# Expert first-layer matmuls of the last FFN moved from a stacked float32r hi/lo split to fp32 products on 32-row slices of the array

A Trainium2 kernel in raw Bass, reviewed for correctness before it was run.

## The reference

~~~python
import numpy as np
import jax
import jax.numpy as jnp
def _softmax(x, axis=-1):
    return jax.nn.softmax(x, axis=axis)
def _gelu(x):
    return jax.nn.gelu(x, approximate=True)
def _silu(x):
    return jax.nn.silu(x)
def _sigmoid(x):
    return jax.nn.sigmoid(x)
def _layernorm(x, axis=-1, eps=1e-05):
    m = jnp.mean(x, axis=axis, keepdims=True)
    v = jnp.var(x, axis=axis, keepdims=True)
    return (x - m) / jnp.sqrt(v + eps)
def _scatter_add(tgt, idx, src, axis=0):
    return tgt.at[idx].add(src)
def _segment_sum(src, seg, n):
    return jax.ops.segment_sum(src, seg, n)
kernel_name = 'mk_metaformer_d2_conv_nchw1024_r4_f7f9a3'
def setup_inputs(seed: int=0):
    np.random.seed(seed)
    _w = jnp.asarray
    def _rec_inputs():
        import jax
        import jax.numpy as jnp
        _gk = jax.random.key(seed)
        x = -0.0002023 + 1 * jax.random.normal(jax.random.fold_in(_gk, 1), (32, 256, 14, 14), jnp.float32)
        return x
    x = _rec_inputs()
    def _L0_conv_setup():
        import jax, jax.numpy as jnp
        import numpy as np
        EPS = 1e-05
        def _extract3x3(x, stride=1):
            B, C, H, W = x.shape
            xp = jnp.pad(x, ((0, 0), (0, 0), (1, 1), (1, 1)))
            Ho = (H + 2 - 3) // stride + 1
            Wo = (W + 2 - 3) // stride + 1
            pats = [xp[:, :, i:i + (Ho - 1) * stride + 1:stride, j:j + (Wo - 1) * stride + 1:stride] for i in range(3) for j in range(3)]
            return jnp.stack(pats, axis=2).reshape(B, C * 9, Ho, Wo)
        def _amm(patches, centroids, lut, inv_temp):
            B, D, H, W = patches.shape
            ncb, k, sub = centroids.shape
            v = patches.reshape(B, ncb, sub, H * W).transpose(0, 3, 1, 2)
            scores = 2.0 * jnp.einsum('blcs,cks->blck', v, centroids) - jnp.sum(centroids * centroids, -1)[None, None]
            attn = jax.nn.softmax(scores * inv_temp, axis=-1)
            out = jnp.einsum('blck,cko->blo', attn, lut)
            return out.transpose(0, 2, 1).reshape(B, -1, H, W)
        def _bn(x, g, b):
            m = x.mean((0, 2, 3), keepdims=True)
            v = x.var((0, 2, 3), keepdims=True)
            return g[None, :, None, None] * (x - m) * jax.lax.rsqrt(v + EPS) + b[None, :, None, None]
        key = jax.random.key(seed)
        ks = jax.random.split(key, 8)
        B, C, H, W = (32, 256, 14, 14)
        width, out_c, K = (64, 256, 16)
        return {'x': jax.random.normal(ks[0], (B, C, H, W), jnp.float32), 'c1_centroids': jax.random.normal(ks[1], (C // 4, K, 4), jnp.float32), 'c1_lut': jax.random.normal(ks[2], (C // 4, K, width), jnp.float32) * 0.05, 'c1_invt': jnp.ones((), jnp.float32), 'c2_centroids': jax.random.normal(ks[3], (width, K, 9), jnp.float32), 'c2_lut': jax.random.normal(ks[4], (width, K, width), jnp.float32) * 0.05, 'c2_invt': jnp.ones((), jnp.float32), 'c3_centroids': jax.random.normal(ks[5], (width // 4, K, 4), jnp.float32), 'c3_lut': jax.random.normal(ks[6], (width // 4, K, out_c), jnp.float32) * 0.05, 'c3_invt': jnp.ones((), jnp.float32), 'bn1_g': jnp.ones((width,), jnp.float32), 'bn1_b': jnp.zeros((width,), jnp.float32), 'bn2_g': jnp.ones((width,), jnp.float32), 'bn2_b': jnp.zeros((width,), jnp.float32), 'bn3_g': jnp.ones((out_c,), jnp.float32), 'bn3_b': jnp.zeros((out_c,), jnp.float32)}
    _L0_conv_all = _L0_conv_setup()
    _L0_conv_in = {k: v for k, v in _L0_conv_all.items() if k in ('c1_centroids', 'c1_lut', 'c1_invt', 'c2_centroids', 'c2_lut', 'c2_invt', 'c3_centroids', 'c3_lut', 'c3_invt', 'bn1_g', 'bn1_b', 'bn2_g', 'bn2_b', 'bn3_g', 'bn3_b')}
    del _L0_conv_all
    def _L0_ffn_setup():
        import jax, jax.numpy as jnp
        import numpy as np
        TOP_K = 2
        key = jax.random.key(seed)
        k1, k2, k3 = jax.random.split(key, 3)
        B, S, H, E, D = (4, 256, 256, 32, 256)
        x = jax.random.normal(k1, (B, S, H), dtype=jnp.float32)
        router_w = jax.random.normal(k2, (E, H), dtype=jnp.float32) * (1.0 / np.sqrt(H))
        bound = float(np.sqrt(6.0 / ((1.0 + 0.01 ** 2) * H)))
        expert_weights = jax.random.uniform(k3, (E, H, D), dtype=jnp.float32, minval=-bound, maxval=bound)
        return {'x': x, 'router_w': router_w, 'expert_weights': expert_weights}
    _L0_ffn_all = _L0_ffn_setup()
    _L0_ffn_in = {k: v for k, v in _L0_ffn_all.items() if k in ('router_w', 'expert_weights')}
    del _L0_ffn_all
    def _L1_conv_setup():
        import jax, jax.numpy as jnp
        import numpy as np
        key = jax.random.key(seed)
        ks = jax.random.split(key, 7)
        B, C, H, W = (16, 256, 32, 32)
        E, R = (8, 16)
        return {'x': jax.random.normal(ks[0], (B, C, H, W), dtype=jnp.float32), 'W1': jax.random.normal(ks[1], (E, R, C), dtype=jnp.float32) * 0.03, 'b1': jax.random.normal(ks[2], (E, R), dtype=jnp.float32) * 0.01, 'W2': jax.random.normal(ks[3], (E, C, R), dtype=jnp.float32) * 0.03, 'b2': jax.random.normal(ks[4], (E, C), dtype=jnp.float32) * 0.01, 'Wg': jax.random.normal(ks[5], (E, C), dtype=jnp.float32) * 0.03, 'bg': jax.random.normal(ks[6], (E,), dtype=jnp.float32) * 0.01}
    _L1_conv_all = _L1_conv_setup()
    _L1_conv_in = {k: v for k, v in _L1_conv_all.items() if k in ('W1', 'b1', 'W2', 'b2', 'Wg', 'bg')}
    del _L1_conv_all
    def _L1_ffn_setup():
        import jax, jax.numpy as jnp
        import numpy as np
        BS, L, D = (4, 512, 256)
        H, E, K = (8, 16, 2)
        HD = D // H
        I = 1024 // H
        key = jax.random.key(seed)
        ks = jax.random.split(key, 10)
        s = lambda k, shp, fan: jax.random.normal(k, shp, jnp.float32) / np.sqrt(fan)
        return {'x': jax.random.normal(ks[0], (BS, L, D), jnp.float32), 'Wm': s(ks[1], (D, D), D), 'bm': jnp.zeros((D,), jnp.float32), 'expert_emb': jax.random.normal(ks[2], (HD, E), jnp.float32), 'W1': s(ks[3], (E, HD, I), HD), 'b1': jnp.zeros((E, I), jnp.float32), 'W2': s(ks[4], (E, I, HD), I), 'b2': jnp.zeros((E, HD), jnp.float32), 'Wo': s(ks[5], (D, D), D), 'bo': jnp.zeros((D,), jnp.float32)}
    _L1_ffn_all = _L1_ffn_setup()
    _L1_ffn_in = {k: v for k, v in _L1_ffn_all.items() if k in ('Wm', 'bm', 'expert_emb', 'W1', 'b1', 'W2', 'b2', 'Wo', 'bo')}
    del _L1_ffn_all
    return {'x': x, 'L0_conv_c1_centroids': _L0_conv_in['c1_centroids'], 'L0_conv_c1_lut': _L0_conv_in['c1_lut'], 'L0_conv_c1_invt': _L0_conv_in['c1_invt'], 'L0_conv_c2_centroids': _L0_conv_in['c2_centroids'], 'L0_conv_c2_lut': _L0_conv_in['c2_lut'], 'L0_conv_c2_invt': _L0_conv_in['c2_invt'], 'L0_conv_c3_centroids': _L0_conv_in['c3_centroids'], 'L0_conv_c3_lut': _L0_conv_in['c3_lut'], 'L0_conv_c3_invt': _L0_conv_in['c3_invt'], 'L0_conv_bn1_g': _L0_conv_in['bn1_g'], 'L0_conv_bn1_b': _L0_conv_in['bn1_b'], 'L0_conv_bn2_g': _L0_conv_in['bn2_g'], 'L0_conv_bn2_b': _L0_conv_in['bn2_b'], 'L0_conv_bn3_g': _L0_conv_in['bn3_g'], 'L0_conv_bn3_b': _L0_conv_in['bn3_b'], 'L0_ffn_router_w': _L0_ffn_in['router_w'], 'L0_ffn_expert_weights': _L0_ffn_in['expert_weights'], 'L1_conv_W1': _L1_conv_in['W1'], 'L1_conv_b1': _L1_conv_in['b1'], 'L1_conv_W2': _L1_conv_in['W2'], 'L1_conv_b2': _L1_conv_in['b2'], 'L1_conv_Wg': _L1_conv_in['Wg'], 'L1_conv_bg': _L1_conv_in['bg'], 'L1_ffn_Wm': _L1_ffn_in['Wm'], 'L1_ffn_bm': _L1_ffn_in['bm'], 'L1_ffn_expert_emb': _L1_ffn_in['expert_emb'], 'L1_ffn_W1': _L1_ffn_in['W1'], 'L1_ffn_b1': _L1_ffn_in['b1'], 'L1_ffn_W2': _L1_ffn_in['W2'], 'L1_ffn_b2': _L1_ffn_in['b2'], 'L1_ffn_Wo': _L1_ffn_in['Wo'], 'L1_ffn_bo': _L1_ffn_in['bo']}
def reference(x, L0_conv_c1_centroids, L0_conv_c1_lut, L0_conv_c1_invt, L0_conv_c2_centroids, L0_conv_c2_lut, L0_conv_c2_invt, L0_conv_c3_centroids, L0_conv_c3_lut, L0_conv_c3_invt, L0_conv_bn1_g, L0_conv_bn1_b, L0_conv_bn2_g, L0_conv_bn2_b, L0_conv_bn3_g, L0_conv_bn3_b, L0_ffn_router_w, L0_ffn_expert_weights, L1_conv_W1, L1_conv_b1, L1_conv_W2, L1_conv_b2, L1_conv_Wg, L1_conv_bg, L1_ffn_Wm, L1_ffn_bm, L1_ffn_expert_emb, L1_ffn_W1, L1_ffn_b1, L1_ffn_W2, L1_ffn_b2, L1_ffn_Wo, L1_ffn_bo):
    import jax
    import jax.numpy as jnp
    def _L0_conv_ref(x, c1_centroids, c1_lut, c1_invt, c2_centroids, c2_lut, c2_invt, c3_centroids, c3_lut, c3_invt, bn1_g, bn1_b, bn2_g, bn2_b, bn3_g, bn3_b):
        import jax, jax.numpy as jnp
        import numpy as np
        EPS = 1e-05
        def _extract3x3(x, stride=1):
            B, C, H, W = x.shape
            xp = jnp.pad(x, ((0, 0), (0, 0), (1, 1), (1, 1)))
            Ho = (H + 2 - 3) // stride + 1
            Wo = (W + 2 - 3) // stride + 1
            pats = [xp[:, :, i:i + (Ho - 1) * stride + 1:stride, j:j + (Wo - 1) * stride + 1:stride] for i in range(3) for j in range(3)]
            return jnp.stack(pats, axis=2).reshape(B, C * 9, Ho, Wo)
        def _amm(patches, centroids, lut, inv_temp):
            B, D, H, W = patches.shape
            ncb, k, sub = centroids.shape
            v = patches.reshape(B, ncb, sub, H * W).transpose(0, 3, 1, 2)
            scores = 2.0 * jnp.einsum('blcs,cks->blck', v, centroids) - jnp.sum(centroids * centroids, -1)[None, None]
            attn = jax.nn.softmax(scores * inv_temp, axis=-1)
            out = jnp.einsum('blck,cko->blo', attn, lut)
            return out.transpose(0, 2, 1).reshape(B, -1, H, W)
        def _bn(x, g, b):
            m = x.mean((0, 2, 3), keepdims=True)
            v = x.var((0, 2, 3), keepdims=True)
            return g[None, :, None, None] * (x - m) * jax.lax.rsqrt(v + EPS) + b[None, :, None, None]
        identity = x
        out = _amm(x, c1_centroids, c1_lut, c1_invt)
        out = jax.nn.relu(_bn(out, bn1_g, bn1_b))
        out = _amm(_extract3x3(out, 1), c2_centroids, c2_lut, c2_invt)
        out = jax.nn.relu(_bn(out, bn2_g, bn2_b))
        out = _amm(out, c3_centroids, c3_lut, c3_invt)
        out = _bn(out, bn3_g, bn3_b)
        return jax.nn.relu(out + identity)
    def _L0_ffn_ref(x, router_w, expert_weights):
        import jax, jax.numpy as jnp
        import numpy as np
        TOP_K = 2
        B, S, H = x.shape
        E = router_w.shape[0]
        T = B * S
        logits = jnp.einsum('bsh,eh->bse', x, router_w)
        rw = jax.nn.softmax(logits, axis=-1).reshape(T, E)
        x_flat = x.reshape(T, H)
        vals, idx = jax.lax.top_k(rw, TOP_K)
        w_masked = jnp.zeros_like(rw).at[jnp.arange(T)[:, None], idx].set(vals)
        def body(acc, we):
            w_e, W_e = we
            return (acc + x_flat * w_e[:, None] @ W_e, None)
        out_flat, _ = jax.lax.scan(body, jnp.zeros((T, H), dtype=x.dtype), (w_masked.T, expert_weights))
        return out_flat.reshape(B, S, H)
    def _L1_conv_ref(x, W1, b1, W2, b2, Wg, bg):
        import jax, jax.numpy as jnp
        import numpy as np
        y = jnp.mean(x, axis=(2, 3))
        gate = jax.nn.softmax(y @ Wg.T + bg, axis=1)
        h = jax.nn.relu(jnp.einsum('bc,erc->ber', y, W1) + b1)
        s = jnp.einsum('ber,ecr->bec', h, W2) + b2
        scale = jax.nn.sigmoid(jnp.einsum('bec,be->bc', s, gate))
        return x * scale[:, :, None, None]
    def _L1_ffn_ref(x, Wm, bm, expert_emb, W1, b1, W2, b2, Wo, bo):
        import jax, jax.numpy as jnp
        import numpy as np
        BS, L, D = (4, 512, 256)
        H, E, K = (8, 16, 2)
        HD = D // H
        I = 1024 // H
        bs, L_, d = x.shape
        h = x @ Wm + bm
        t = h.reshape(bs * L_ * H, HD)
        logits = t @ expert_emb
        w = jax.nn.softmax(logits, axis=-1)
        topw, topi = jax.lax.top_k(w, K)
        hmid = jax.nn.gelu(jnp.einsum('td,edi->tei', t, W1) + b1, approximate=False)
        eo = jnp.einsum('tei,eio->teo', hmid, W2) + b2
        sel = jnp.take_along_axis(eo, topi[:, :, None], axis=1)
        comb = (sel * topw[:, :, None]).sum(axis=1)
        out = comb.reshape(bs, L_, d)
        return out @ Wo + bo
    def _gn(v, G=32, eps=1e-05):
        B_, C_, H_, W_ = v.shape
        g = v.reshape(B_, G, C_ // G, H_, W_)
        m = jnp.mean(g, axis=(2, 3, 4), keepdims=True)
        s = jnp.var(g, axis=(2, 3, 4), keepdims=True)
        return ((g - m) / jnp.sqrt(s + eps)).reshape(v.shape)
    def _ln_c(v, eps=1e-06):
        m = jnp.mean(v, axis=1, keepdims=True)
        s = jnp.var(v, axis=1, keepdims=True)
        return (v - m) / jnp.sqrt(s + eps)
    def _ln_t(v, eps=1e-05):
        m = jnp.mean(v, axis=-1, keepdims=True)
        s = jnp.var(v, axis=-1, keepdims=True)
        return (v - m) / jnp.sqrt(s + eps)
    def _to_tokens(v):
        B_, C_, H_, W_ = v.shape
        return v.reshape(B_, C_, H_ * W_).transpose(0, 2, 1)
    def _from_tokens(t, like):
        B_, C_, H_, W_ = like.shape
        return t.transpose(0, 2, 1).reshape(B_, C_, H_, W_)
    x = x + _L0_conv_ref(_ln_c(x), L0_conv_c1_centroids, L0_conv_c1_lut, L0_conv_c1_invt, L0_conv_c2_centroids, L0_conv_c2_lut, L0_conv_c2_invt, L0_conv_c3_centroids, L0_conv_c3_lut, L0_conv_c3_invt, L0_conv_bn1_g, L0_conv_bn1_b, L0_conv_bn2_g, L0_conv_bn2_b, L0_conv_bn3_g, L0_conv_bn3_b)
    t = _to_tokens(x)
    t = t + _L0_ffn_ref(_ln_t(t), L0_ffn_router_w, L0_ffn_expert_weights)
    x = _from_tokens(t, x)
    x = x + _L1_conv_ref(_ln_c(x), L1_conv_W1, L1_conv_b1, L1_conv_W2, L1_conv_b2, L1_conv_Wg, L1_conv_bg)
    t = _to_tokens(x)
    t = t + _L1_ffn_ref(_ln_t(t), L1_ffn_Wm, L1_ffn_bm, L1_ffn_expert_emb, L1_ffn_W1, L1_ffn_b1, L1_ffn_W2, L1_ffn_b2, L1_ffn_Wo, L1_ffn_bo)
    x = _from_tokens(t, x)
    return x
_drawn_inputs = setup_inputs
def setup_inputs(seed=0):
    import zlib
    import numpy as np
    out = dict(_drawn_inputs(seed))
    spreads = {'L0_conv_bn1_g': (1.0, 0.2),
     'L0_conv_bn1_b': (0.0, 0.1),
     'L0_conv_bn2_g': (1.0, 0.2),
     'L0_conv_bn2_b': (0.0, 0.1),
     'L0_conv_bn3_g': (1.0, 0.2),
     'L0_conv_bn3_b': (0.0, 0.1),
     'L1_ffn_bm': (0.0, 0.1),
     'L1_ffn_b1': (0.0, 0.314),
     'L1_ffn_b2': (0.0, 0.1),
     'L1_ffn_bo': (0.0, 0.1)}
    factors = {'L1_conv_W1': 43.34,
     'L1_conv_b1': 64.0,
     'L1_conv_W2': 33.655,
     'L1_conv_b2': 64.0,
     'L1_conv_Wg': 64.0,
     'L1_conv_bg': 64.0}
    for name, (base, spread) in spreads.items():
        noise = np.random.default_rng([zlib.crc32(name.encode()), seed]).standard_normal(out[name].shape)
        drawn = base * np.exp(spread * noise) if base else spread * noise
        out[name] = jnp.asarray(drawn.astype(out[name].dtype))
    for name, factor in factors.items():
        out[name] = (out[name] * factor).astype(out[name].dtype)
    return out
~~~

## The kernel before

This version passed the check below.

Parts that the change does not touch are left out, as marked.

~~~python
from contextlib import ExitStack
import concourse.bass as bass
from concourse import mybir
F32 = mybir.dt.float32
F32R = mybir.dt.float32r
U32 = mybir.dt.uint32
ALU = mybir.AluOpType
ACT = mybir.ActivationFunctionType
AX = mybir.AxisListType
B, C, HH = 32, 256, 14
HW = HH * HH
IMGS = 2
CH = IMGS * HW
T = B // IMGS
SUB = 98
NSUB = CH // SUB
PADW = 16
PADHW = PADW * PADW
WID = 64
KC = 16
E0 = 32
NH, NE, HD, HID = 8, 16, 32, 128
NEG = -3.0e38
EPS_LN_C, EPS_LN_T = 1e-6, 1e-5
# ... lines 25 to 46 left out
def build(nc, x, c1T, c2T, c3T, invts, lut1, lut2, lut3, bn1, bn2, bn3, routerT, w_moe,
          se_w1T, se_b1, se_w2T, se_b2, se_wgT, se_bg, wm, bm, emb, w1, b1, w2, b2, wo, bo, out):
    with ExitStack() as ctx:
        def sb(name, shape, dt=F32):
            return ctx.enter_context(nc.sbuf_tensor(name, shape, dt))
        def sem(name):
            return nc.alloc_semaphore(name=name)
# ... lines 54 to 61 left out
        V = sb("V", [128, 2, T, CH])
        BIG = sb("BIG", [128, E0 * 2 * C])
        OUT = BIG[:, 0:2 * T * CH].rearrange("p (h t c) -> p h t c", h=2, t=T)
        YS = sb("YS", [128, T, 2, IMGS])
# ... lines 66 to 100 left out
        psMO = ps_ctx.enter_context(nc.psum_tensor("psMO", [128, 2, 512], F32))
        psN = ps_ctx.enter_context(nc.psum_tensor("psN", [128, 2, 512], F32))
        ps4 = ps_ctx.enter_context(nc.psum_tensor("ps4", [128, 4, 512], F32))
        psM, psO = psMO[:, 0], psMO[:, 1]
        psS, psZ = ps4[:, 0:2], ps4[:, 2:4]
        ROWS = 128
        TILES = -(-2 * B * HW // ROWS) + E0
        TILES += -TILES % 4
        ZQ = 4 * T
        ZF = TILES * ROWS * C // (ZQ * 128)
        xg_d = nc.dram_tensor("xg_d", [TILES * ROWS, C], F32)
        zeros = ex[:].rearrange("p h c -> p (h c)")[:, 0:ZF]
        s_zero, s_zf = sem("s_zero"), sem("s_zf")
        ypad_d = nc.dram_tensor("ypad_d", [WID, B * PADHW + 64], F32)
# ... lines 115 to 216 left out
        class Norm:
# ... lines 218 to 226 left out
            def dve_dev(self, eng, t, src, dst):
                wait_alone(eng, self.mean, t + 1)
                eng.tensor_tensor(dst, src, self.bank[:, 0:CH].unsqueeze(1).to_broadcast([128, 2, CH]),
                                  ALU.subtract).then_inc(self.dev, 1)
            def act_square(self, eng, t, d):
                wait(eng, self.dev, t + 1)
# ... lines 233 to 247 left out
        def bn_coefs(name, halves, P, gb):
            s = sem(f"{name}_bn")
            with nc.Block() as block:
                @block.vector
                def _(eng):
# ... lines 253 to 261 left out
                    eng.wait_ge(s, 5)
                    eng.tensor_tensor(bnb[0:P, 0:halves], g[:, :, 1], bnt[0:P, 0:halves], ALU.subtract).then_inc(s, 1)
                @block.scalar
                def _(eng):
# ... lines 266 to 270 left out
        ROUNDS = ((0, 1, 2, 3), (4, 5, 6, 7))
        HALF = CH // 2
        YA = BIG[:, 7168:7168 + T * HALF].rearrange("p (t c) -> p t c", t=T)
        YB = BIG[:, 2 * T * CH:2 * T * CH + T * HALF].rearrange("p (t c) -> p t c", t=T)
        def amm8(name, first, KP, which, cT, lut, blocks, extent, Y, SR):
            per = 64 // blocks
            with phase() as c2:
                def sb2(n, shape, dt=F32):
                    return c2.enter_context(nc.sbuf_tensor(f"{name}_{n}", shape, dt))
                KR = KP if first else KP + 1
# ... lines 281 to 306 left out
                S = {x: sem(f"{name}_{x}") for x in (
# ... lines 308 to 310 left out
                with nc.Block() as block:
                    @block.sync
                    def _(eng):
# ... lines 314 to 316 left out
                        if not first:
                            eng.wait_ge(S["c"], 1)
                            eng.dma_start(wb_r[KP:KP + 1].rearrange("p b c -> p (b c)").bitcast(F32),
                                          c_hi[0:1].rearrange("p b c -> p (b c)").bitcast(F32)).then_inc(S["row"], 16)
                            eng.wait_ge(S["row"], 16)
                    @block.vector
                    def _(eng):
# ... lines 324 to 337 left out
                        eng.wait_ge(S["c"], 1)
                        eng.tensor_tensor(c_lo, psN[:], c_hi[:].bitcast(F32), ALU.subtract).then_inc(S["c"], 1)
                        eng.wait_ge(S["c"], 2)
                        for q in range(4):
# ... lines 342 to 390 left out
                with nc.Block() as block:
# ... lines 392 to 546 left out
                    def _(eng):
# ... lines 548 to 565 left out
                        for s in range(T + 5):
# ... lines 567 to 569 left out
                            if first and live(n):
                                wait(eng, S["mean"], n + 1)
                                eng.tensor_tensor(V[:, :, n], xs[:, n % 2], psM[:, 0:CH].unsqueeze(1).to_broadcast([128, 2, CH]),
                                                  ALU.subtract).then_inc(S["dev"], 1)
                            if live(f):
                                negmax(f, 1)
# ... lines 576 to 625 left out
        def bn_pairs(name, gb):
            s = sem(f"{name}_bn")
            with nc.Block() as block:
# ... lines 629 to 633 left out
                def _(eng):
# ... lines 635 to 645 left out
                    eng.wait_ge(s, 8)
                    eng.tensor_tensor(bnb[:, 0:1], gb[:, 1:2], bnt[:, 0:1], ALU.subtract).then_inc(s, 1)
                @block.scalar
                def _(eng):
# ... lines 650 to 657 left out
        PQ = 4
        TQ = T // PQ
# ... lines 660 to 685 left out
        with phase() as c2:
            def sb2(n, shape, dt=F32):
                return c2.enter_context(nc.sbuf_tensor(f"c_{n}", shape, dt))
# ... lines 689 to 705 left out
            S = {x: sem(f"c_{x}") for x in (
                "cen", "w", "c", "one", "y", "yr", "nsc", "max", "tr", "nmt", "sc", "exp", "z", "lz", "rec", "bc", "mul", "lut", "out")}
            with nc.Block() as block:
# ... lines 709 to 715 left out
                def _(eng):
# ... lines 717 to 727 left out
                    eng.wait_ge(S["c"], 2)
                    eng.tensor_tensor(c_lo[:], psN[:, 0, 0:256], c_hi[:].bitcast(F32), ALU.subtract).then_inc(S["c"], 1)
                    eng.wait_ge(S["c"], 3)
                    for q in range(4):
# ... lines 732 to 887 left out
        NT = T * NSUB
        yg_d = nc.dram_tensor("yg_d", [TILES * ROWS, C], F32)
        d_ctx = phase()
        def sbd(name, shape, dt=F32):
            return d_ctx.enter_context(nc.sbuf_tensor(name, shape, dt))
        w_moe_s = BIG
        SLOT = sbd("SLOT", [SUB, NT, 2], U32)
        P12 = sbd("P12", [SUB, NT, 2])
        EID = sbd("EID", [1, TILES], U32)
        GC = 2
        NGR = T // GC
        GS = GC * NSUB
        XB = 5
        r_ctx = ExitStack()
        def sbr(name, shape, dt=F32):
            return r_ctx.enter_context(nc.sbuf_tensor(name, shape, dt))
# ... lines 904 to 915 left out
        MK = sbr("MK", [SUB, 2, GS, E0])
        MS = sbr("MS", [SUB, GS, E0], F32R)
        MM = sbr("MM", [SUB, 2, GS, E0])
# ... lines 919 to 930 left out
        D = {k: sem(f"d_{k}") for k in ("w", "set", "const", "pre", "relu", "x1", "mean", "dev", "sqr", "var", "log", "rstd", "nrm",
# ... lines 932 to 944 left out
        with nc.Block() as block:
# ... lines 946 to 963 left out
            def _(eng):
                eng.memset(before[:], 1.0).then_inc(D["set"], 1)
                eng.iota(iota_i[:, 0:E0], pattern=[[-1, E0]], base=E0, channel_multiplier=0)
                eng.iota(iota_i[:, E0:E0 + TILES], pattern=[[1, TILES]], base=0, channel_multiplier=0)
                eng.iota(iota_i[:, E0 + TILES:], pattern=[[0, 1]], base=0, channel_multiplier=1)
                eng.memset(st[:], 0.0)
                eng.memset(owned[:], 0.0).then_inc(D["set"], 1)
                eng.wait_ge(D["set"], 2)
                eng.affine_select(out=before[:], in_=before[:], compare_op=ALU.is_ge, fill=0.0, base=-1,
                                  pattern=[[1, SUB]], channel_multiplier=-1).then_inc(D["set"], 1)
                eng.tensor_copy(rev[:], iota_i[:, 0:E0])
                eng.tensor_copy(tiles_f[:], iota_i[0:E0, E0:E0 + TILES])
                eng.tensor_copy(expert_f[:], iota_i[0:E0, E0 + TILES:])
                eng.wait_ge(D["set"], 3)
                eng.tensor_copy(before_r[:], before[:]).then_inc(D["const"], 1)
                eng.wait_ge(s_zf, ZQ * 16)
# ... lines 980 to 990 left out
            def _(eng):
# ... lines 992 to 1007 left out
                def deviation(t):
                    wait(eng, D["mean"], t + 1)
                    wait(eng, D["lgd"], t - 1)
                    eng.tensor_tensor(vv[:, t % 2], of_chunk(t), psM[:, 0:CH].unsqueeze(1).to_broadcast([128, 2, CH]),
                                      ALU.subtract).then_inc(D["dev"], 1)
                def normalise(t):
                    wait(eng, D["rstd"], t + 1)
# ... lines 1015 to 1018 left out
                def best(g):
                    wait(eng, D["lgd"], GC * (g + 1))
                    wait(eng, D["exp"], g)
                    step(eng.tensor_reduce(mx[:, 0], lgs, AX.X, ALU.max))
                    eng.tensor_tensor(dl[:], lgs, many(0), ALU.subtract).then_inc(D["dl"], 1)
                    eng.wait_ge(D["dl"], g + 1)
                    if g == 0:
# ... lines 1026 to 1052 left out
                def place(g):
                    old, new = st[:, g % 2], st[:, (g + 1) % 2]
                    wait(eng, D["nb"], g + 1)
                    step(eng.tensor_copy(col[:, 3:4], nb_ps))
                    step(eng.tensor_scalar(col[:, 5:6], col[:, 3:4], old[:, 1:2], float(ROWS), ALU.subtract, ALU.mult))
                    step(eng.tensor_tensor(vec[:, 2:3], col[:, 5:6], old[:, 2:3], ALU.subtract))
                    eng.tensor_tensor(rhs_v[:], ident[0:E0, 0:E0].unsqueeze(1).to_broadcast([E0, 3, E0]),
                                      vec[:].unsqueeze(2).to_broadcast([E0, 3, E0]), ALU.mult).then_inc(D["rhsv"], 1)
# ... lines 1061 to 1064 left out
                def slots(g):
                    pos = psP[0:SUB, 0:GS * E0].rearrange("p (s e) -> p s e", e=E0)
                    def row(i):
                        return rows_s[:, i].unsqueeze(1).to_broadcast([SUB, GS, E0])
                    wait(eng, D["rowv"], g + 1)
                    wait(eng, D["rank"], g + 1)
                    step(eng.tensor_tensor(am[:], pos, row(0), ALU.is_ge))
                    step(eng.tensor_tensor(am[:], am[:], row(1), ALU.mult))
                    step(eng.tensor_tensor(am[:], am[:], pos, ALU.add))
                    step(eng.tensor_tensor(MM[:], MK[:], am[:].unsqueeze(1).to_broadcast([SUB, 2, GS, E0]), ALU.mult))
                    step(eng.tensor_reduce(sl[:], MM[:], AX.X, ALU.add))
                    part = slice(g * GS, (g + 1) * GS)
                    eng.tensor_copy(SLOT[:, part].rearrange("p s j -> p j s"), sl[:]).then_inc(D["slot"], 1)
                def shares(g):
                    part = slice(g * GS, (g + 1) * GS)
                    wait(eng, D["exp"], g + 1)
                    wait(eng, D["e2"], g + 1)
# ... lines 1082 to 1116 left out
            def _(eng):
# ... lines 1118 to 1135 left out
                for s in range(T + GC + 1):
# ... lines 1137 to 1146 left out
                    if placing and g >= 0:
                        wait(eng, D["rows"], g + 1)
                        eng.activation(rows_s[:].rearrange("p i e -> p (i e)"), rows_ps, ACT.Copy).then_inc(D["rowv"], 1)
                    if s + 1 < T:
# ... lines 1151 to 1161 left out
            def _(eng):
# ... lines 1163 to 1174 left out
                def turn(f, half):
# ... lines 1176 to 1180 left out
                    for k in (2 * half, 2 * half + 1):
                        cols = slice(k * SUB, (k + 1) * SUB)
                        for h in range(2):
                            m = eng.transpose(ps4[0:SUB, 2 * (f % 2) + k // 2, (k % 2) * C + h * 128:(k % 2) * C + h * 128 + 128],
# ... lines 1185 to 1202 left out
                def ranks(g):
# ... lines 1204 to 1210 left out
                    eng.matmul(rows_ps, ones_f[0:E0, 0:SUB], rhs_v[:, 1:3].rearrange("p i e -> p (i e)"),
                               start=True, stop=True).then_inc(D["rows"], 1)
                eng.wait_ge(D["w"], 16)
                for s in range(T + GC + 1):
# ... lines 1215 to 1235 left out
        X = {k: sem(f"x_{k}") for k in ("tr", "ev", "mm", "y")}
        x_ld = [sem(f"x_ld{u}") for u in range(2)]
        x_st = [sem(f"x_st{u}") for u in range(2)]
        PAIRS = TILES // 2
# ... lines 1240 to 1290 left out
        H = {k: sem(f"h_{k}") for k in ("w", "set", "scl", "w0", "y", "tr", "x2", "mean1", "dev1", "sq1", "var1", "log1", "rstd1", "n1",
                                        "ys", "gate", "max", "gexp", "hid", "div", "gtr", "gt", "bc", "mul", "w2", "sgx", "sig", "x3",
                                        "mean2", "dev2", "sq2", "var2", "log2", "rstd2", "n2", "lin", "hs", "lgd", "mx", "dl", "exp")}
        GB = 3
# ... lines 1295 to 1297 left out
        hs_d = nc.dram_tensor("hs_d", [C, T * CH], F32)
        wt_d = nc.dram_tensor("wt_d", [NE, -(-(T * CH) // 256), NH, 256], F32)
        ex_d = nc.dram_tensor("ex_d", [T, SUB, NSUB * NH * NE], F32)
        HE = NH * NE
        SE_E = 8
        SC = sbd("SC", [128, T, 2, IMGS])
# ... lines 1304 to 1317 left out
        bm_s = sbd("bm_s", [128, 2])
        embd = sbd("embd", [128, 4, NE])
        dlf = sbd("dlf", [SUB, NSUB * NH, NE])
        exf = sbd("exf", [SUB, 2, NSUB * NH, NE])
        mxf = sbd("mxf", [SUB, NSUB * NH])
        hs = BIG[:, 2 * T * CH:2 * T * CH + 4 * CH].rearrange("p (u h c) -> p u h c", u=2, h=2)
        sq2, rs2 = ex, at[:, 0]
        psL, psE = ps4[0:SUB, 2], ps4[:, 3]
        gate_ps, hid_ps, gt_ps, bc_ps = psE[0:IMGS, 0:SE_E], psE[:, 16:16 + IMGS], psE[0:SE_E, 32:32 + IMGS], psE[:, 48:48 + IMGS]
        sg_ps = psM[:, 448:448 + 2 * IMGS]
        def live(c):
            return 0 <= c < T
        def both(row):
            return row.unsqueeze(1).to_broadcast([128, 2, CH])
        with nc.Block() as block:
            @block.sync
            def _(eng):
                for dst, src in ((w1t[:], se_w1T.rearrange("(h p) e -> p h e", p=128)), (wgt[:], se_wgT.rearrange("(h p) e -> p h e", p=128)),
                                 (w2t[:], se_w2T), (b1t[:], se_b1), (b2t[:], se_b2), (bgt[:], se_bg),
                                 (wm_s[:], wm.rearrange("(h p) e -> p h e", p=128)), (bm_s[:], bm)):
                    eng.dma_start(dst, src).then_inc(H["w"], 16)
                eng.wait_ge(H["set"], 1)
                for q in range(4):
                    eng.dma_start(embd[32 * q:32 * q + 32, q], emb).then_inc(H["w"], 16)
# ... lines 1342 to 1350 left out
            def _(eng):
                eng.memset(embd[:], 0.0).then_inc(H["set"], 1)
                for c in range(T):
                    wait(eng, H["w0"], c - GB + 1)
# ... lines 1355 to 1360 left out
            def _(eng):
# ... lines 1362 to 1373 left out
                def deviation_1(c):
                    wait(eng, H["mean1"], c + 1)
                    eng.tensor_tensor(OUT[:, :, c], V[:, :, c], both(psM[:, 0:CH]), ALU.subtract).then_inc(H["dev1"], 1)
                def normalise_1(c):
                    wait(eng, H["rstd1"], c + 1)
# ... lines 1379 to 1393 left out
                def excite(c):
# ... lines 1395 to 1399 left out
                    for h in range(2):
                        for b in range(IMGS):
                            w_ = slice(b * HW, (b + 1) * HW)
                            m = eng.scalar_tensor_tensor(out=V[:, h, c, w_], in0=OUT[:, h, c, w_], scalar=SC[:, c, h, b:b + 1],
                                                         in1=V[:, h, c, w_], op0=ALU.mult, op1=ALU.add)
                    m.then_inc(H["x3"], 1)
                def deviation_2(c):
                    wait(eng, H["mean2"], c + 1)
                    wait(eng, H["lin"], c - 1)
                    eng.tensor_tensor(vv[:, c % 2], V[:, :, c], both(psO[:, 0:CH]), ALU.subtract).then_inc(H["dev2"], 1)
                def normalise_2(c):
                    wait(eng, H["rstd2"], c + 1)
                    eng.tensor_tensor(vv[:, c % 2], vv[:, c % 2], both(rs2), ALU.mult).then_inc(H["n2"], 1)
                def choose(c):
                    lgs = psL.rearrange("p (s e) -> p s e", e=NE)
                    wait(eng, H["lgd"], c + 1)
                    eng.tensor_reduce(mxf[:], lgs, AX.X, ALU.max).then_inc(H["mx"], 1)
                    wait(eng, H["mx"], c + 1)
                    wait(eng, H["exp"], c)
                    eng.tensor_tensor(dlf[:], lgs, mxf[:].unsqueeze(2).to_broadcast([SUB, NSUB * NH, NE]),
                                      ALU.subtract).then_inc(H["dl"], 1)
                eng.wait_ge(H["w"], 16 * 12)
                eng.tensor_scalar(w1t[:], w1t[:], 1.0 / HW, None, ALU.mult)
# ... lines 1423 to 1601 left out
                        gate_out(s - 4)
                    if live(s - 2):
                        variance_1(s - 2)
                    if live(s - 3):
                        gate_in(s - 3)
                    if live(s - 1):
                        turn(s - 1)
                    if live(s - 5):
                        variance_2(s - 5)
                    if live(s - 3):
                        gate_turn(s - 3)
                    if live(s - 6):
                        logits(s - 6)
                    if live(s - 3):
                        gate_spread(s - 3)
                    if live(s - 4):
                        mean_2(s - 4)
        d_ctx.close()
        NTOK = B * HW
        UT = 256
        BLK = 512
        UNITS = [(UT * (w // 2), UT, 4 * (w % 2), 4) for w in range(2 * (NTOK // UT))]
        UNITS.append((NTOK // UT * UT, NTOK % UT, 0, NH))
        NU = len(UNITS)
        NG = 4 * NU
        NB = 2
        PARTS = [(c * UT, min(UT, NTOK - c * UT)) for c in range(-(-NTOK // UT))]
        w1_s = BIG[:, 0:NE * HID].rearrange("p (e i) -> p e i", e=NE)
        hid = BIG[:, 0:16 * BLK].rearrange("p (m c) -> p m c", m=8)
        gacc = BIG[:, 16 * BLK:20 * BLK].rearrange("p (a c) -> p a c", a=2)
        gsum = BIG[:, 20 * BLK:24 * BLK].rearrange("p (a c) -> p a c", a=2)
        wb = BIG[:, 24 * BLK:30 * BLK].rearrange("p (a c) -> p a c", a=3)
        fin = BIG[:, 30 * BLK:30 * BLK + 2 * UT].rearrange("p (a c) -> p a c", a=2)
        stk = xv[:].rearrange("p a u h c -> p (a u h c)")[:, 0:4 * BLK].rearrange("p (a c) -> p a c", a=2)
        comb = ex[:].rearrange("p h c -> p (h c)")[:, 0:2 * UT].rearrange("p (a c) -> p a c", a=2)
        w1_r = sb("w1_r", [128, NE, HID], F32R)
        w2_s = sb("w2_s", [HID, NE, HD])
        b1_s = sb("b1_s", [HID, NE])
        b2_s = sb("b2_s", [128, 4])
        wo_s = sb("wo_s", [128, 2, C])
        bo_s = sb("bo_s", [128, 2])
        foldm = sb("fold", [128, HD])
        x_r = sb("x_r", [128, 2, NB * BLK], F32R)
        Q = {k: sem(f"q_{k}") for k in ("w", "set", "hi", "lo", "mm1", "gel", "put", "got", "acc", "rt")}
        q_wst = sem("q_wst")
        q_ex = [sem(f"q_ex{a}") for a in range(2)]
        q_stk = [sem(f"q_stk{a}") for a in range(2)]
        q_wb = [sem(f"q_wb{a}") for a in range(3)]
        q_st = [sem(f"q_st{a}") for a in range(2)]
        ps_ctx.close()
        psA = [ctx.enter_context(nc.psum_tensor(f"psA{a}", [128, NB * BLK], F32)) for a in range(3)]
        psY = [ctx.enter_context(nc.psum_tensor(f"psY{a}", [128, BLK], F32)) for a in range(2)]
        RT2 = 16
        EQ, M1, L2, M2, EXP = range(5)
        rt = sb("rt", [SUB, 6, NSUB * NH, NE])
        rs16 = sb("rs16", [SUB, 6, NSUB * NH])
        rev16 = sb("rev16", [SUB, NE])
        rev_i = sb("rev_i", [SUB, NE], U32)
        wts = sb("wts", [128, CH])
        FOLD = {4 * w + 6: w for w in range(NU)}
        LAST = {8 * c + 11 + m_: (c, m_) for c in range(len(PARTS) - 1) for m_ in range(2)}
        LAST.update({4 * NU + 3 + m_: (len(PARTS) - 1, m_) for m_ in range(2)})
        NEEDED = [8 * ((CH * r) // UT) for r in range(T)]
        ROUTE = {NEEDED[r] - (3 if r == 1 else 2): r for r in range(1, T)}
        STEPS, LOADS = {}, {}
        for r in range(1, T):
            begin = max(0, NEEDED[r] - 10)
            LOADS.setdefault(max(0, begin - 2), []).append(r)
            for i in range(RT2):
                k = begin + (i // 2 if r > 1 else i * 5 // RT2)
                STEPS.setdefault(k, []).append((r, i))
        SLOTS = 4 * NU + 5
        EXTRAS, EXTRA_USE, BLOCK_USE, uses = {}, {}, {}, 1
        for k in range(SLOTS):
            EXTRAS[k] = [kind for kind, table in (("fold", FOLD), ("last", LAST), ("route", ROUTE)) if k in table]
            for kind in EXTRAS[k]:
                EXTRA_USE[kind, k] = uses
                uses += 1
            for b in range(NB if 0 < k <= NG else 0):
                BLOCK_USE[k - 1, b] = uses
                uses += 1
        def done_group(g):
            return BLOCK_USE[g, NB - 1] + 1 if g >= 0 else 0
        STORES = []
        for tok, n in PARTS:
# ... lines 1687 to 1690 left out
        GATE_STORES = []
# ... lines 1692 to 1699 left out
        def route(eng, r, steps):
            L = lambda i: rt[:, i + r % 2 if i == EXP else i]
            S_ = lambda i: rs16[:, i]
            many = lambda i: rs16[:, i].unsqueeze(2).to_broadcast([SUB, NSUB * NH, NE])
            revb = rev16[:].unsqueeze(1).to_broadcast([SUB, NSUB * NH, NE])
            for i in steps:
                if i == 0:
                    wait(eng, q_ex[r % 2], (r // 2 + 1) * 16)
                wait(eng, Q["rt"], r * RT2 + i)
                if i == 0:
                    m = eng.tensor_reduce(S_(0), L(EXP), AX.X, ALU.max)
# ... lines 1711 to 1726 left out
                if i == 13:
                    m = eng.tensor_tensor(L(M2), L(M1), L(M2), ALU.add)
                if i == 14:
                    m = eng.tensor_tensor(L(M2), L(EXP), L(M2), ALU.mult)
                if i == 15:
                    m = eng.tensor_tensor(L(M1), L(M2), many(5), ALU.mult)
                m.then_inc(Q["rt"], 1)
        def route_load(eng, r):
            wait(eng, Q["rt"], (r - 1) * RT2)
            eng.dma_start(rt[:, EXP + r % 2].rearrange("p s e -> p (s e)"), ex_d.ap()[r]).then_inc(q_ex[r % 2], 16)
        def route_pe(eng, r, use):
            wait(eng, Q["rt"], (r + 1) * RT2)
            wait(eng, Q["got"], use - 1)
            for s in range(NSUB):
                m = eng.transpose(psY[use % 2][:, s * SUB:(s + 1) * SUB],
                                  rt[:, M1, s * NH:(s + 1) * NH].rearrange("p h e -> p (h e)"), ident[0:SUB, 0:SUB])
            m.then_inc(Q["put"], 1)
        def route_copy(eng, r, use):
            wait(eng, Q["put"], use + 1)
            wait(eng, q_wst, stored_gates(r))
            eng.tensor_copy(wts[:], psY[use % 2][:, 0:CH]).then_inc(Q["got"], 1)
        def route_store(eng, r, use):
            wait(eng, Q["got"], use + 1)
            for c, at_, off, n in GATE_STORES[r]:
                for h in range(NH):
                    eng.dma_start(wt_d.ap()[:, c, h, at_:at_ + n], wts[h * NE:(h + 1) * NE, off:off + n]).then_inc(q_wst, 16)
        def heads_load(eng, w):
            wait(eng, Q["lo"], w - 1)
            tok, n, head, heads = UNITS[w]
            for r in range(4):
                eng.dma_start(stk[32 * r:32 * r + 32, w % 2, 0:heads * n].rearrange("p (q c) -> p q c", q=heads),
                              hs_d.ap()[32 * head:32 * (head + heads), tok:tok + n].rearrange(
                                  "(q p) c -> p q c", q=heads)).then_inc(q_stk[w % 2], 16)
        def gates_load(eng, g):
            wait(eng, Q["got"], done_group(g - 3))
            tok, n, head, heads = UNITS[g // 4]
            for e in range(4):
                src = wt_d.ap()[g % 4 * 4 + e, tok // UT, head:head + heads, 0:n]
                eng.dma_start(wb[32 * e:32 * e + 32, g % 3].rearrange("p (q c) -> p q c", q=heads),
                              src.partition_broadcast(32)).then_inc(q_wb[g % 3], 16)
        with nc.Block() as block:
            @block.sync
            def _(eng):
                route_load(eng, 0)
                for q in range(4):
                    eng.dma_start(w1_s[32 * q:32 * q + 32], w1).then_inc(Q["w"], 16)
                eng.dma_start(w2_s[:], w2).then_inc(Q["w"], 16)
                eng.dma_start(b1_s[:], b1).then_inc(Q["w"], 16)
                eng.dma_start(b2_s[:], b2).then_inc(Q["w"], 16)
                eng.dma_start(wo_s[:], wo.rearrange("(h p) e -> p h e", p=128)).then_inc(Q["w"], 16)
                eng.dma_start(bo_s[:], bo).then_inc(Q["w"], 16)
                eng.wait_ge(Q["w"], 9 * 16)
                route_store(eng, 0, 0)
                eng.wait_ge(q_wst, stored_gates(1))
            @block.tensor
            def _(eng):
                route_pe(eng, 0, 0)
            @block.gpsimd
            def _(eng):
                eng.iota(rev_i[:], pattern=[[-1, NE]], base=NE, channel_multiplier=0).then_inc(Q["set"], 1)
                eng.wait_ge(Q["set"], 1)
                eng.tensor_copy(rev16[:], rev_i[:]).then_inc(Q["set"], 1)
                eng.wait_ge(Q["set"], 2)
                eng.memset(foldm[:], 0.0).then_inc(Q["set"], 1)
                for r in range(4):
                    eng.wait_ge(Q["set"], r + 3)
                    eng.affine_select(out=foldm[:], in_=foldm[:], compare_op=ALU.not_equal, fill=1.0,
                                      base=-32 * r, pattern=[[-1, HD]], channel_multiplier=1).then_inc(Q["set"], 1)
            @block.vector
            def _(eng):
                eng.wait_ge(Q["w"], 9 * 16)
                eng.tensor_copy(w1_r[:], w1_s[:]).then_inc(Q["hi"], 1)
                eng.wait_ge(Q["hi"], 1)
                for row in (32, 96):
                    rows = slice(row, row + 32)
                    eng.tensor_tensor(w1_r[rows], w1_s[rows], w1_r[rows].bitcast(F32), ALU.subtract)
                eng.wait_ge(Q["set"], 2)
                route(eng, 0, range(RT2))
                route_copy(eng, 0, 0)
            @block.scalar
            def _(eng):
                eng.preload_act_table_set("gelu_and_others")
        with nc.Block() as block:
            @block.sync
            def _(eng):
                heads_load(eng, 0)
                gates_load(eng, 0)
                gates_load(eng, 1)
                for k in range(SLOTS):
                    if k % 4 == 0 and k // 4 + 1 < NU:
                        heads_load(eng, k // 4 + 1)
                    for r in LOADS.get(k, ()):
                        route_load(eng, r)
                    if k in ROUTE:
                        route_store(eng, ROUTE[k], EXTRA_USE["route", k])
                    if k + 2 < NG:
                        wait(eng, q_wst, stored_gates(sum(need <= k + 2 for need in NEEDED)))
                        gates_load(eng, k + 2)
                    if k in LAST:
                        c, m_ = LAST[k]
                        wait(eng, Q["got"], EXTRA_USE["last", k] + 1)
                        for image, at_, off, n in STORES[c]:
                            eng.dma_start(out[image, m_ * 128:(m_ + 1) * 128, at_:at_ + n],
                                          fin[:, m_, off:off + n]).then_inc(q_st[m_], 16)
                for m_ in range(2):
                    eng.wait_ge(q_st[m_], stored(len(PARTS)))
            @block.gpsimd
            def _(eng):
                def split(w):
                    wait(eng, q_stk[w % 2], (w // 2 + 1) * 64)
                    wait(eng, Q["mm1"], 16 * (w - 1))
                    eng.tensor_copy(x_r[:, w % 2], stk[:, w % 2]).then_inc(Q["hi"], 1)
                    wait(eng, Q["hi"], w + 2)
                    eng.tensor_tensor(x_r[64:128, w % 2], stk[64:128, w % 2], x_r[64:128, w % 2].bitcast(F32),
                                      ALU.subtract).then_inc(Q["lo"], 1)
                    wait(eng, Q["lo"], w + 1)
                split(0)
                for w in range(NU):
                    if w + 1 < NU:
                        split(w + 1)
                    for g in range(1, 4):
                        a = 3 * w + g - 1
                        wait(eng, Q["got"], done_group(4 * w + g))
                        wait(eng, Q["acc"], a)
                        eng.tensor_tensor(gacc[:, w % 2], gacc[:, w % 2], gsum[:, a % 2], ALU.add).then_inc(Q["acc"], 1)
            @block.tensor
            def _(eng):
                def first(m):
                    w = m // 16
                    if m % 16 == 0:
                        wait(eng, Q["lo"], w + 1)
                    wait(eng, Q["gel"], m - 2)
                    for b in range(NB):
                        mm = eng.matmul(psA[m % 3][:, b * BLK:(b + 1) * BLK], w1_r[:, m % 16],
                                        x_r[:, w % 2, b * BLK:(b + 1) * BLK], start=True, stop=True)
                    mm.then_inc(Q["mm1"], 1)
                def second(g, b):
                    use = BLOCK_USE[g, b]
                    wait(eng, Q["gel"], 4 * g + 4)
                    wait(eng, Q["got"], use - 1)
                    for e in range(4):
                        mm = eng.matmul(psY[use % 2][32 * e:32 * e + 32, :], w2_s[:, g % 4 * 4 + e],
                                        hid[:, (4 * g + e) % 8, b * BLK:(b + 1) * BLK], start=True, stop=True,
                                        tile_position=(0, 32 * e))
                    mm.then_inc(Q["put"], 1)
                def fold(w, use):
                    tok, n, head, heads = UNITS[w]
                    wait(eng, Q["acc"], 3 * w + 3)
                    wait(eng, Q["got"], use - 1)
                    for q in range(heads):
                        mm = eng.matmul(psY[use % 2][q % 4 * 32:q % 4 * 32 + 32, q // 4 * n:(q // 4 + 1) * n], foldm[:],
                                        gacc[:, w % 2, q * n:(q + 1) * n], start=True, stop=True,
                                        tile_position=(0, q % 4 * 32))
                    mm.then_inc(Q["put"], 1)
                def last(c, m_, use):
                    n = PARTS[c][1]
                    wait(eng, Q["got"], max(use - 1, EXTRA_USE["fold", 4 * min(2 * c + 1, NU - 1) + 6] + 1))
                    for h in range(2):
                        mm = eng.matmul(psY[use % 2][:, 0:n], wo_s[:, h, m_ * 128:(m_ + 1) * 128], comb[:, h, 0:n],
                                        start=(h == 0), stop=(h == 1))
                    mm.then_inc(Q["put"], 1)
                for k in range(SLOTS):
                    for e in range(4):
# ... lines 1890 to 1897 left out
                        if e == 2 and 0 < k <= NG:
                            for b in range(NB):
                                second(k - 1, b)
            @block.scalar
            def _(eng):
                for m in range(4 * NG):
                    if m % 4 == 0:
                        wait(eng, Q["put"], done_group(m // 4 - 2))
                    wait(eng, Q["mm1"], m + 1)
                    eng.activation(hid[:, m % 8], psA[m % 3][:], ACT.Gelu,
                                   bias=b1_s[:, m % 16:m % 16 + 1]).then_inc(Q["gel"], 1)
            @block.vector
            def _(eng):
                def weigh(g, b):
# ... lines 1912 to 1915 left out
                    if g % 4 == 0:
                        dst = gacc[:, w % 2, b * BLK:(b + 1) * BLK]
                        if b == 0 and w > 1:
                            wait(eng, Q["put"], EXTRA_USE["fold", 4 * w - 2] + 1)
                    else:
                        a = 3 * w + g % 4 - 1
                        dst = gsum[:, a % 2, b * BLK:(b + 1) * BLK]
                        if b == 0:
                            wait(eng, Q["acc"], a - 1)
                    wait(eng, Q["put"], use + 1)
                    eng.scalar_tensor_tensor(out=dst, in0=psY[use % 2][:], scalar=b2_s[:, g % 4:g % 4 + 1],
                                             in1=wb[:, g % 3, b * BLK:(b + 1) * BLK], op0=ALU.add,
                                             op1=ALU.mult).then_inc(Q["got"], 1)
                def combine(w, use):
                    tok, n, head, heads = UNITS[w]
                    wait(eng, Q["put"], use + 1)
                    dst = comb[:, 0:2, 0:n] if heads == NH else comb[:, w % 2, 0:n]
                    src = psY[use % 2][:, 0:2 * n].rearrange("p (a c) -> p a c", a=2) if heads == NH else psY[use % 2][:, 0:n]
                    eng.tensor_copy(dst, src).then_inc(Q["got"], 1)
                def finish(c, m_, use):
                    n = PARTS[c][1]
                    wait(eng, Q["put"], use + 1)
                    wait(eng, q_st[m_], stored(c))
                    eng.scalar_tensor_tensor(out=fin[:, m_, 0:n], in0=psY[use % 2][:, 0:n], scalar=bo_s[:, m_:m_ + 1],
                                             in1=tokens(c)[:, m_], op0=ALU.add, op1=ALU.add).then_inc(Q["got"], 1)
                for k in range(SLOTS):
                    if "fold" in EXTRAS[k]:
# ... lines 1943 to 1945 left out
                    if "route" in EXTRAS[k]:
                        route_copy(eng, ROUTE[k], EXTRA_USE["route", k])
                    for b in range(NB if 0 < k <= NG else 0):
                        weigh(k - 1, b)
                    for r, i in STEPS.get(k, ()):
# ... lines 1951 to 1984 left out
def kernel(**inputs):
# ... lines 1986 to 1991 left out
    args = [nc.dram_tensor(k, v.shape, _mybir.dt.from_np(v.dtype), kind="ExternalInput").ap() for k, v in ins.items()]
    args.append(nc.dram_tensor("out", (B, C, HW), _mybir.dt.float32, kind="ExternalOutput").ap())
# ... lines 1994 to 1997 left out
~~~

## The change

The first expert layer has a contraction of only 32, and the old version filled 128 rows with rounded and residual copies of weights and activations so that one float32r product recovered fp32 accuracy. This version multiplies the fp32 data directly and spreads consecutive matmuls over the four 32-row groups, using the four copies of `w1` and of the heads that are already loaded. It removes the GpSimd splitting, the Vector rounding of the weights, the buffers `w1_r` and `x_r`, and two semaphores. Reuse of `stk` is now gated by matmul completion instead of by the split.

~~~diff
--- before.py
+++ after.py
@@ -1625,25 +1625,23 @@
         NU = len(UNITS)
         NG = 4 * NU
         NB = 2
         PARTS = [(c * UT, min(UT, NTOK - c * UT)) for c in range(-(-NTOK // UT))]
-        w1_s = BIG[:, 0:NE * HID].rearrange("p (e i) -> p e i", e=NE)
         hid = BIG[:, 0:16 * BLK].rearrange("p (m c) -> p m c", m=8)
         gacc = BIG[:, 16 * BLK:20 * BLK].rearrange("p (a c) -> p a c", a=2)
         gsum = BIG[:, 20 * BLK:24 * BLK].rearrange("p (a c) -> p a c", a=2)
         wb = BIG[:, 24 * BLK:30 * BLK].rearrange("p (a c) -> p a c", a=3)
         fin = BIG[:, 30 * BLK:30 * BLK + 2 * UT].rearrange("p (a c) -> p a c", a=2)
         stk = xv[:].rearrange("p a u h c -> p (a u h c)")[:, 0:4 * BLK].rearrange("p (a c) -> p a c", a=2)
         comb = ex[:].rearrange("p h c -> p (h c)")[:, 0:2 * UT].rearrange("p (a c) -> p a c", a=2)
-        w1_r = sb("w1_r", [128, NE, HID], F32R)
+        w1_s = sb("w1_s", [128, NE, HID])
         w2_s = sb("w2_s", [HID, NE, HD])
         b1_s = sb("b1_s", [HID, NE])
         b2_s = sb("b2_s", [128, 4])
         wo_s = sb("wo_s", [128, 2, C])
         bo_s = sb("bo_s", [128, 2])
         foldm = sb("fold", [128, HD])
-        x_r = sb("x_r", [128, 2, NB * BLK], F32R)
-        Q = {k: sem(f"q_{k}") for k in ("w", "set", "hi", "lo", "mm1", "gel", "put", "got", "acc", "rt")}
+        Q = {k: sem(f"q_{k}") for k in ("w", "set", "mm1", "gel", "put", "got", "acc", "rt")}
         q_wst = sem("q_wst")
         q_ex = [sem(f"q_ex{a}") for a in range(2)]
         q_stk = [sem(f"q_stk{a}") for a in range(2)]
         q_wb = [sem(f"q_wb{a}") for a in range(3)]
@@ -1750,9 +1748,9 @@
             for c, at_, off, n in GATE_STORES[r]:
                 for h in range(NH):
                     eng.dma_start(wt_d.ap()[:, c, h, at_:at_ + n], wts[h * NE:(h + 1) * NE, off:off + n]).then_inc(q_wst, 16)
         def heads_load(eng, w):
-            wait(eng, Q["lo"], w - 1)
+            wait(eng, Q["mm1"], 16 * (w - 1))
             tok, n, head, heads = UNITS[w]
             for r in range(4):
                 eng.dma_start(stk[32 * r:32 * r + 32, w % 2, 0:heads * n].rearrange("p (q c) -> p q c", q=heads),
                               hs_d.ap()[32 * head:32 * (head + heads), tok:tok + n].rearrange(
@@ -1794,13 +1792,8 @@
                                       base=-32 * r, pattern=[[-1, HD]], channel_multiplier=1).then_inc(Q["set"], 1)
             @block.vector
             def _(eng):
                 eng.wait_ge(Q["w"], 9 * 16)
-                eng.tensor_copy(w1_r[:], w1_s[:]).then_inc(Q["hi"], 1)
-                eng.wait_ge(Q["hi"], 1)
-                for row in (32, 96):
-                    rows = slice(row, row + 32)
-                    eng.tensor_tensor(w1_r[rows], w1_s[rows], w1_r[rows].bitcast(F32), ALU.subtract)
                 eng.wait_ge(Q["set"], 2)
                 route(eng, 0, range(RT2))
                 route_copy(eng, 0, 0)
             @block.scalar
@@ -1831,20 +1824,9 @@
                 for m_ in range(2):
                     eng.wait_ge(q_st[m_], stored(len(PARTS)))
             @block.gpsimd
             def _(eng):
-                def split(w):
-                    wait(eng, q_stk[w % 2], (w // 2 + 1) * 64)
-                    wait(eng, Q["mm1"], 16 * (w - 1))
-                    eng.tensor_copy(x_r[:, w % 2], stk[:, w % 2]).then_inc(Q["hi"], 1)
-                    wait(eng, Q["hi"], w + 2)
-                    eng.tensor_tensor(x_r[64:128, w % 2], stk[64:128, w % 2], x_r[64:128, w % 2].bitcast(F32),
-                                      ALU.subtract).then_inc(Q["lo"], 1)
-                    wait(eng, Q["lo"], w + 1)
-                split(0)
                 for w in range(NU):
-                    if w + 1 < NU:
-                        split(w + 1)
                     for g in range(1, 4):
                         a = 3 * w + g - 1
                         wait(eng, Q["got"], done_group(4 * w + g))
                         wait(eng, Q["acc"], a)
@@ -1853,13 +1835,14 @@
             def _(eng):
                 def first(m):
                     w = m // 16
                     if m % 16 == 0:
-                        wait(eng, Q["lo"], w + 1)
+                        wait(eng, q_stk[w % 2], (w // 2 + 1) * 64)
                     wait(eng, Q["gel"], m - 2)
                     for b in range(NB):
-                        mm = eng.matmul(psA[m % 3][:, b * BLK:(b + 1) * BLK], w1_r[:, m % 16],
-                                        x_r[:, w % 2, b * BLK:(b + 1) * BLK], start=True, stop=True)
+                        p = 32 * (2 * (m % 2) + b)
+                        mm = eng.matmul(psA[m % 3][:, b * BLK:(b + 1) * BLK], w1_s[p:p + 32, m % 16],
+                                        stk[p:p + 32, w % 2, b * BLK:(b + 1) * BLK], start=True, stop=True)
                     mm.then_inc(Q["mm1"], 1)
                 def second(g, b):
                     use = BLOCK_USE[g, b]
                     wait(eng, Q["gel"], 4 * g + 4)
~~~

## The check

The check is the build for the chip, then a run in the instruction-level simulator with its race detector on. The run must end, and the outputs must be finite and agree with the reference within bounds. The ways it can end:

A. it passes
B. a data race: two accesses to the same memory (SBUF, PSUM or DRAM) that nothing orders, a PSUM bank conflict among them
C. a semaphore race: a wait that different increments can meet, or an increment or clear that is not ordered with a wait and can change what the wait sees
D. deadlock or hang: instructions wait on each other for ever, whether the build finds the cycle, the simulator stops, or the run times out
E. NaN or inf turns up in an output or on the way
F. wrong values: finite, but they differ from the reference by more than the check allows
G. a read of memory that was never written or still holds another tile's data, or an access out of bounds
H. the build refuses the kernel: no space, an operand or instruction that the hardware rules do not allow, or a check of the builder such as low-precision accumulation
I. the chip stops the program with an error

## The review, before the run

**Operands of `first`.** `p = 32 * (2 * (m % 2) + b)` takes 0 and 32 for even `m`, and 64 and 96 for odd `m`. All four row blocks of `w1_s` hold the same `w1`, since the loop `w1_s[32 * q:32 * q + 32]` runs for q = 0..3. All four row blocks of `stk` hold the same heads. Every choice of `p` therefore yields the same 32-term product, in fp32. The old sum was (w_hi + w_lo)(x_hi + x_lo), so the numerics do not get worse.

**Initialisation.** `stk[:, w % 2]` is filled over all 1024 columns. That is 4 heads × 256 for units 0..47 and 8 heads × 128 for unit 48 (6272 − 6144 = 128). `w1_s` is fully written, and `Q["w"]` still receives nine DMAs against `9 * 16`.

**`w1_s` storage.** It can no longer alias `BIG`, because `hid` occupies `BIG[:, 0:16 * BLK]` while the weights are still read. It now has its own tensor of 8 KiB per partition. With `w1_r` and `x_r` gone (8 KiB each), the net is 8 KiB less, so space is safe. The first Block ends after sync waits on `Q["w"]`, the same ordering that `w2_s` relies on.

**Reuse of `stk`.** `heads_load(w)` overwrites the slot of unit w−2 after `wait(eng, Q["mm1"], 16 * (w - 1))`, which covers units 0..w−2 exactly. The increment sits on the b = 1 matmul only. The Trainium skill's TensorE page says matmuls finish in program order, also across row tiles, and the old `x_r` reuse rested on the same increment. Safe.

**`q_stk`.** Each load adds 4 × 16 = 64, and the PE waits for `(w // 2 + 1) * 64`. The next load on that semaphore is issued only after unit w's matmuls, so increments of two loads cannot mix.

**Deadlock.** At slot k (a multiple of 4) sync waits for mm1 ≥ 4k, which is the PE's slots 0..k−1. Those slots need weighing up to group k−3. Its gates were loaded at sync slot k−5 or before the loop, ahead of this wait. The unit being loaded is first used at slot k+4. In the previous slot, `gates_load(k + 1)` already waits for `done_group(k - 2)`, so the new wait adds little. No cycle.

**PSUM.** `psA` is three tensors of two banks and `psY` is two of one bank, eight in all. The b = 0 and b = 1 matmuls write different banks. The next `m` uses another `psA`. `psA[m % 3]` is rewritten only after `gel >= m - 2`, which covers activation m−3. No two row tiles share a bank in flight.

**GpSimd.** Only the `gacc` additions remain, with unchanged `got` and `acc` waits. No shown line still uses `Q["hi"]`, `Q["lo"]`, `w1_r` or `x_r`.

**Least trusted place.** The new matmul reads `w1_s[p:p + 32, m % 16]` and `stk[p:p + 32, ...]` without a `tile_position`. The two neighbouring matmuls that leave the origin, in `second` and `fold`, both state theirs: `tile_position=(0, 32 * e)` and `tile_position=(0, q % 4 * 32)`. Both of those reach offset 96.

The Trainium skill's TensorE page requires the row tile to match where the SBUF operands start, and a mismatch is refused. The version therefore depends on the builder deriving (p, 0) by itself for all four values of `p`. No shown line proves that it does, least of all for p = 96, which is already reached at m = 1, b = 1. A default of (0, 0), or an inference that rejects the last quadrant, would stop the build at this line. Writing `tile_position=(p, 0)` would close the question. If the builder does infer all four positions, nothing else found here fails.

Chances: A 0.42, B 0.04, C 0.01, D 0.02, E 0.01, F 0.03, G 0.01, H 0.45, I 0.01.

Forecast: H

## The result

The version passed the check. It also gave the right result on a Trainium2 chip.

## Which parts matter

Each of these was run through the same check:

- the change without its part at lines 1644 to 1645 (from `x_r = sb("x_r", [128, 2, NB * BLK], F32R)`) of the kernel before: passed the check

## Why

**Row positions.** The riskiest line was `p = 32 * (2 * (m % 2) + b)` followed by a matmul without `tile_position`. The values are 0 and 32 for even `m`, and 64 and 96 for odd `m`. Both operands start at the same `p`: `w1_s[p:p + 32, m % 16]` and `stk[p:p + 32, w % 2, ...]`. The build accepted all four, and the outputs were right in the simulator and on a chip. Starting the two operands at different partitions would have left them without one common row tile; that was not run.

**Which copy is read.** The choice of `p` does not change the result, because each row block holds the same data. `eng.dma_start(w1_s[32 * q:32 * q + 32], w1)` runs for four values of `q`, and `heads_load` fills `stk[32 * r:32 * r + 32, ...]` for four values of `r`. The old code turned rows 32–63 and 96–127 of the weights, and rows 64–127 of the heads, into residuals. Those residuals went into `w1_r` and `x_r`, never into `w1_s` or `stk`, and both steps are gone. A 32-row product that read `w1_r` or `x_r` would have used a residual in place of the value for some `p`.

**Numerics.** The old float32r product summed four partial products over 128 rows. The new one has 32 fp32 terms. The values agreed with the reference within the bounds.

**Weights and `hid`.** The old `w1_s` was a view of `BIG[:, 0:NE * HID]`, the first 2048 columns. `hid` covers the first 8192. That was harmless while `w1_r` held the live weights. Now the matmuls read `w1_s` throughout, so it needs its own storage, and `sb("w1_s", [128, NE, HID])` gives it. Keeping the view would have let the first Gelu outputs overwrite weights still in use.

**Reuse of `stk`.** `heads_load(w)` overwrites the slot of unit w − 2. It waits for `16 * (w - 1)` on `mm1`, which is every matmul group of units 0 to w − 2. The increment sits on the `b = 1` matmul, and matmuls complete in order. A wait one unit shorter would have let the DMA write under a running matmul.

**Arrival of `stk`.** Each load adds 4 × 16 = 64, and the PE waits for `(w // 2 + 1) * 64`. The next load on that semaphore is issued only after unit w's matmuls, so two loads cannot mix their increments. The last unit has 8 heads of 128 tokens, which fills the same 1024 columns as 4 heads of 256.

**Progress.** In a slot k that loads a unit (k a multiple of 4), sync first reaches `heads_load`, which waits for 4k matmul groups. The gates that the PE's earlier slots depend on were loaded by sync in earlier slots or before the loop, ahead of that wait. The run ended.

**PSUM.** The two blocks of one `m` write different banks, and successive `m` use different `psA` tensors. `wait(eng, Q["gel"], m - 2)` holds the fourth group until the first has been read by the activation. Two row tiles in one bank at once would have been a conflict.

**Space.** The run without the part at lines 1644 to 1645 kept `x_r` and the old semaphore list, and it passed. So dropping them is cleanup: the kernel fits with 8 KiB more per partition, and nothing depends on their absence.

The evidence does not settle how the builder chooses the row tile, whether `tile_position=(p, 0)` would behave the same (not run), or whether the four row groups overlap in time (not measured).

## On a chip

The version gave the right result on a Trainium2 chip, so its result on these inputs is confirmed there. In general, the Trainium skill's PSUM page says that two matmuls from different row tiles writing one bank and quadrant at the same time raise an error or silently give wrong sums; that the simulator catches this is not shown. Here the `psA` indexing and the `gel` wait keep row tiles that are in flight together in separate banks.

## The review in hindsight

The review forecast H at 0.45 against 0.42 for a pass, and the version passed. Its checks of storage, `mm1`, `q_stk`, progress and PSUM banks all held.

The step that went wrong is the weight given to "A default of (0, 0), or an inference that rejects the last quadrant, would stop the build at this line." It assumed that an omitted `tile_position` might not follow the operands.

The comparison behind it was weak. `second` and `fold` pass `(0, 32 * e)` and `(0, q % 4 * 32)`: row 0 in both, with only the column moving. They do not show whether a row offset must be stated.

The same TensorE page that the review cites fixes the row by where the operands start in SBUF and lists 0, 32, 64 and 96 as starts. That makes the position derivable and 96 legal. No shown line proves that the builder derives it, so some doubt was fair; making it the likeliest outcome was not.

## What to carry to other kernels

When a matmul moves to a 32-row slice, check that both operands start at the same one of 0, 32, 64 or 96, that the copy in that slice holds the plain data, and that concurrent row tiles write different PSUM banks. When a conversion step is removed, check every buffer it shielded: a staging view that aliased other storage now has to live as long as its new reader. Move the wait that guards reuse to the new last reader, and count it over the whole unit. A missing optional argument is weak ground for forecasting a refusal when the operands already determine its value.
